# On-chip memory layout of the attention and feed-forward scratch buffers, with one scratch tensor retired

A Trainium2 kernel in raw Bass, reviewed for correctness before it was run.

## The reference

~~~python
import numpy as np
import jax
import jax.numpy as jnp
def _softmax(x, axis=-1):
    return jax.nn.softmax(x, axis=axis)
def _gelu(x):
    return jax.nn.gelu(x, approximate=True)
def _silu(x):
    return jax.nn.silu(x)
def _sigmoid(x):
    return jax.nn.sigmoid(x)
def _layernorm(x, axis=-1, eps=1e-05):
    m = jnp.mean(x, axis=axis, keepdims=True)
    v = jnp.var(x, axis=axis, keepdims=True)
    return (x - m) / jnp.sqrt(v + eps)
def _scatter_add(tgt, idx, src, axis=0):
    return tgt.at[idx].add(src)
def _segment_sum(src, seg, n):
    return jax.ops.segment_sum(src, seg, n)
kernel_name = 'mk_adaln_d1_jaxref_r2_f84720'
def setup_inputs(seed: int=0):
    np.random.seed(seed)
    _w = jnp.asarray
    def _L0_attn_setup():
        import jax, jax.numpy as jnp
        import numpy as np
        EPS_FEAT = 1.0 + 0.0001
        EPS_DEN = 1e-06
        def _linear_attention(x, W_qkv, b_qkv, W_out, b_out, num_heads=16):
            B, L, D = x.shape
            H = num_heads
            E = D // H
            qkv = x @ W_qkv + b_qkv
            q, k, v = jnp.split(qkv, 3, axis=-1)
            q = q.reshape(B, L, H, E)
            k = k.reshape(B, L, H, E)
            v = v.reshape(B, L, H, E)
            q = jax.nn.elu(q * E ** (-0.5)) + EPS_FEAT
            k = jax.nn.elu(k) + EPS_FEAT
            qL = jnp.moveaxis(q, 1, 0)
            kL = jnp.moveaxis(k, 1, 0)
            vL = jnp.moveaxis(v, 1, 0)
            kv0 = jnp.zeros((B, H, E, E), dtype=x.dtype)
            ks0 = jnp.zeros((B, H, E), dtype=x.dtype)
            def step(carry, qkv_t):
                kv_s, k_s = carry
                q_t, k_t, v_t = qkv_t
                kv_s = kv_s + jnp.einsum('bhe,bhf->bhef', k_t, v_t)
                k_s = k_s + k_t
                num = jnp.einsum('bhe,bhef->bhf', q_t, kv_s)
                den = jnp.einsum('bhe,bhe->bh', q_t, k_s)[..., None] + EPS_DEN
                return ((kv_s, k_s), num / den)
            _, out = jax.lax.scan(step, (kv0, ks0), (qL, kL, vL))
            out = jnp.moveaxis(out, 0, 1).reshape(B, L, D)
            return out @ W_out + b_out
        key = jax.random.key(seed)
        k1, k2, k3 = jax.random.split(key, 3)
        B, L, D = (4, 2048, 512)
        x = jax.random.normal(k1, (B, L, D), dtype=jnp.float32)
        W_qkv = jax.random.normal(k2, (D, 3 * D), dtype=jnp.float32) / np.sqrt(D)
        b_qkv = jnp.zeros((3 * D,), dtype=jnp.float32)
        W_out = jax.random.normal(k3, (D, D), dtype=jnp.float32) / np.sqrt(D)
        b_out = jnp.zeros((D,), dtype=jnp.float32)
        return {'x': x, 'W_qkv': W_qkv, 'b_qkv': b_qkv, 'W_out': W_out, 'b_out': b_out}
    _L0_attn_in = _L0_attn_setup()
    def _L0_ffn_setup():
        import jax, jax.numpy as jnp
        import numpy as np
        DIM = 512
        HIDDEN = 1536
        SCALE = 1.0 / 127.0
        def _dequant(w_int, dtype):
            return w_int.astype(dtype) * jnp.asarray(SCALE, dtype)
        key = jax.random.key(seed)
        k_x, k_g, k_u, k_d = jax.random.split(key, 4)
        x = jax.random.normal(k_x, (4, 1024, DIM), dtype=jnp.float32)
        w_gate = jax.random.randint(k_g, (HIDDEN, DIM), -127, 128, dtype=jnp.int32)
        w_up = jax.random.randint(k_u, (HIDDEN, DIM), -127, 128, dtype=jnp.int32)
        w_down = jax.random.randint(k_d, (DIM, HIDDEN), -127, 128, dtype=jnp.int32)
        return {'x': x, 'w_gate': w_gate, 'w_up': w_up, 'w_down': w_down}
    _L0_ffn_in = _L0_ffn_setup()
    _L0_c = _w((lambda *s: np.random.randn(*s).astype(np.float32) * 0.05)(1, 512))
    _L0_wmod = _w((lambda *s: np.random.randn(*s).astype(np.float32) * 0.05)(512, 6 * 512) * 512 ** (-0.5))
    _d = {'L0_attn_x': _L0_attn_in['x'], 'L0_attn_W_qkv': _L0_attn_in['W_qkv'], 'L0_attn_b_qkv': _L0_attn_in['b_qkv'], 'L0_attn_W_out': _L0_attn_in['W_out'], 'L0_attn_b_out': _L0_attn_in['b_out'], 'L0_ffn_w_gate': _L0_ffn_in['w_gate'], 'L0_ffn_w_up': _L0_ffn_in['w_up'], 'L0_ffn_w_down': _L0_ffn_in['w_down'], 'L0_c': _L0_c, 'L0_wmod': _L0_wmod}
    _x0 = _d['L0_attn_x']
    _d['L0_attn_x'] = jax.random.normal(jax.random.fold_in(jax.random.key(seed), 1), (1, 8192, 512), dtype=_x0.dtype)
    del _x0
    return _d
def reference(L0_attn_x, L0_attn_W_qkv, L0_attn_b_qkv, L0_attn_W_out, L0_attn_b_out, L0_ffn_w_gate, L0_ffn_w_up, L0_ffn_w_down, L0_c, L0_wmod):
    def _L0_attn_ref(x, W_qkv, b_qkv, W_out, b_out):
        import jax, jax.numpy as jnp
        import numpy as np
        EPS_FEAT = 1.0 + 0.0001
        EPS_DEN = 1e-06
        def _linear_attention(x, W_qkv, b_qkv, W_out, b_out, num_heads=16):
            B, L, D = x.shape
            H = num_heads
            E = D // H
            qkv = x @ W_qkv + b_qkv
            q, k, v = jnp.split(qkv, 3, axis=-1)
            q = q.reshape(B, L, H, E)
            k = k.reshape(B, L, H, E)
            v = v.reshape(B, L, H, E)
            q = jax.nn.elu(q * E ** (-0.5)) + EPS_FEAT
            k = jax.nn.elu(k) + EPS_FEAT
            qL = jnp.moveaxis(q, 1, 0)
            kL = jnp.moveaxis(k, 1, 0)
            vL = jnp.moveaxis(v, 1, 0)
            kv0 = jnp.zeros((B, H, E, E), dtype=x.dtype)
            ks0 = jnp.zeros((B, H, E), dtype=x.dtype)
            def step(carry, qkv_t):
                kv_s, k_s = carry
                q_t, k_t, v_t = qkv_t
                kv_s = kv_s + jnp.einsum('bhe,bhf->bhef', k_t, v_t)
                k_s = k_s + k_t
                num = jnp.einsum('bhe,bhef->bhf', q_t, kv_s)
                den = jnp.einsum('bhe,bhe->bh', q_t, k_s)[..., None] + EPS_DEN
                return ((kv_s, k_s), num / den)
            _, out = jax.lax.scan(step, (kv0, ks0), (qL, kL, vL))
            out = jnp.moveaxis(out, 0, 1).reshape(B, L, D)
            return out @ W_out + b_out
        return _linear_attention(x, W_qkv, b_qkv, W_out, b_out)
    def _L0_ffn_ref(x, w_gate, w_up, w_down):
        import jax, jax.numpy as jnp
        import numpy as np
        DIM = 512
        HIDDEN = 1536
        SCALE = 1.0 / 127.0
        def _dequant(w_int, dtype):
            return w_int.astype(dtype) * jnp.asarray(SCALE, dtype)
        wg = _dequant(w_gate, x.dtype)
        wu = _dequant(w_up, x.dtype)
        wd = _dequant(w_down, x.dtype)
        gate = jnp.einsum('bsd,hd->bsh', x, wg)
        up = jnp.einsum('bsd,hd->bsh', x, wu)
        h = jax.nn.silu(gate) * up
        return jnp.einsum('bsh,dh->bsd', h, wd)
    x = L0_attn_x
    mod = (_silu(L0_c) @ L0_wmod).reshape(L0_c.shape[0], 6, 1, -1)
    sa, ca, ga, sb, cb, gb = (mod[:, 0], mod[:, 1], mod[:, 2], mod[:, 3], mod[:, 4], mod[:, 5])
    ga = (2 * (ga >= 0) - 1) * jnp.maximum(jnp.abs(ga), 0.25)
    gb = (2 * (gb >= 0) - 1) * jnp.maximum(jnp.abs(gb), 0.25)
    h = _layernorm(x, axis=-1) * (1 + ca) + sa
    x = x + ga * _L0_attn_ref(h, L0_attn_W_qkv, L0_attn_b_qkv, L0_attn_W_out, L0_attn_b_out)
    h = _layernorm(x, axis=-1) * (1 + cb) + sb
    x = x + gb * _L0_ffn_ref(h, L0_ffn_w_gate, L0_ffn_w_up, L0_ffn_w_down)
    return x
_drawn_inputs = setup_inputs
def setup_inputs(seed=0):
    import zlib
    import numpy as np
    out = dict(_drawn_inputs(seed))
    spreads = {'L0_attn_b_qkv': (0.0, 0.1), 'L0_attn_b_out': (0.0, 0.1)}
    factors = {'L0_attn_W_qkv': 4.855}
    for name, (base, spread) in spreads.items():
        noise = np.random.default_rng([zlib.crc32(name.encode()), seed]).standard_normal(out[name].shape)
        drawn = base * np.exp(spread * noise) if base else spread * noise
        out[name] = jnp.asarray(drawn.astype(out[name].dtype))
    for name, factor in factors.items():
        out[name] = (out[name] * factor).astype(out[name].dtype)
    return out
~~~

## The kernel before

This version passed the check below.

Parts that the change does not touch are left out, as marked.

~~~python
from collections import namedtuple
from contextlib import ExitStack
import numpy as np
import concourse.bass as bass
from concourse import mybir
F32 = mybir.dt.float32
F32R = mybir.dt.float32r
I32 = mybir.dt.int32
ALU = mybir.AluOpType
ACT = mybir.ActivationFunctionType
AX = mybir.AxisListType
P = 128
L = 8192
D = 512
HID = 1536
E = 32
C = D // P
HB = HID // P
HPC = P // E
GT = 4
GN = GT * P
NG = L // GN
UNITS = 3 * C
FT = 2 * GT
FG = L // (FT * P)
EPS_LN = 1e-5
EPS_FEAT = 1e-4
EPS_DEN = 1e-6
Q_SCALE = float(E) ** -0.5
EXACT = 1024.0
SA, CA, SB, CB = range(4)
A11, A12, A22, A21, S2, S4, S1, S3 = range(8)
B11, B21, T1, T4, T2, B22, T3 = range(7)
SA_MOD, CA_MOD, GA_MOD, SB_MOD, CB_MOD, GB_MOD = range(6)
W_SCALE = float(np.float32(1.0 / 127.0))
Programs = namedtuple("Programs", "sync gpsimd scalar vector tensor")
Signals = namedtuple("Signals", "wide_ready wd_in xt_ps xf_ready a_ready y_gated y_ready y_out xr_ready state_ready ktok_ready op_ready pj_ready part_out b_ready sum_made b_high")
Shared = namedtuple("Shared", "xg xf h_hi h_lo ring b_hi b_lo full wd silu_sum saved gate h y x_res gb_row pairs sums dn")
Turned = namedtuple("Turned", "kt qt v r_den probs prod turned_prod k_sum a_hi a_lo")
Later = namedtuple("Later", "wd h_hi h_lo y_rows full")
def wait(eng, sem, value):
    if not isinstance(value, int) or value > 0:
        eng.wait_ge(sem, value)
def groups(eng, first, last, body, begin=0):
    for g in range(begin, first):
        body(g, g % 2)
    with eng.Fori(first // 2, last // 2) as pair:
        for parity in range(2):
            body(pair * 2 + parity, parity)
    for g in range(last, NG):
        body(g, g % 2)
def build(nc, x, w_qkv, b_qkv, b_cols, w_out, b_out, c_vec, c_row, w_mod, w_mod_t, ffn_words, out):
    top = ExitStack()
    with top:
        def sem(name):
            return top.enter_context(nc.semaphore(name))
        def sbuf(stack, name, shape, dt=F32):
            return stack.enter_context(nc.sbuf_tensor(name, shape, dt))
        def psum(stack, name, shape):
            return stack.enter_context(nc.psum_tensor(name, shape, F32))
        x_mid = nc.dram_tensor("x_mid", (L, D), F32, kind="Internal").ap()
        gb_dram = nc.dram_tensor("gb_dram", (1, D), F32, kind="Internal").ap()
        downs = nc.dram_tensor("downs", (HB, P, D), F32, kind="Internal").ap()
        parts = nc.dram_tensor("parts", (HB, P, 8, 2, P), F32, kind="Internal").ap()
        ident = sbuf(top, "ident", [P, P])
        mod_col = sbuf(top, "mod_col", [P, 4, C])
        half_neg = sbuf(top, "half_neg", [P, FT])
        wide = sbuf(top, "wide", [1, 1], I32)
        raw = ExitStack()
        for name in ("below_hi", "below_lo"):
            sbuf(raw, name, [P, C, 4 * D])
        full = sbuf(raw, "full", [P, 4 * C, GN])
        wd, h_hi, h_lo = (sbuf(raw, name, [P, HB, D], F32R) for name in ("wd", "h_hi", "h_lo"))
        sbuf(raw, "above_h", [P, D])
        y_rows = sbuf(raw, "y_rows", [P, 2, D])
        raw.close()
        w_hi = sbuf(top, "w_hi", [P, C, 4 * D], F32R)
        w_lo = sbuf(top, "w_lo", [P, C, 4 * D], F32R)
        xt_hi, xt_lo = [None, None], [None, None]
        kt, qt, v, r_den = [None, None], [None, None], [None, None], [None, None]
        for i in range(2):
            xt_hi[i] = sbuf(top, f"xt_hi{i}", [P, C, GN], F32R)
            xt_lo[i] = sbuf(top, f"xt_lo{i}", [P, C, GN], F32R)
        for i in range(2):
            kt[i] = sbuf(top, f"kt{i}", [P, C, GN])
            qt[i] = sbuf(top, f"qt{i}", [P, C, GN])
            v[i] = sbuf(top, f"v{i}", [P, GT, D])
        r_den[1] = sbuf(top, "r_den1", [P, C, GN])
        probs = sbuf(top, "probs", [P, HPC, C * P])
        prod = sbuf(top, "prod", [P, 2, GN])
        turned_prod = sbuf(top, "turned_prod", [P, GN])
        k_sum = sbuf(top, "k_sum", [P, 2, GN])
        a_hi = sbuf(top, "a_hi", [P, D], F32R)
        a_lo = sbuf(top, "a_lo", [P, D], F32R)
        r_den[0] = sbuf(top, "r_den0", [P, C, GN])
        turned = Turned(kt, qt, v, r_den, probs, prod, turned_prod, k_sum, a_hi, a_lo)
        later = Later(wd, h_hi, h_lo, y_rows, full)
        ga_row = sbuf(top, "ga_row", [P, D])
        gabo_row = sbuf(top, "gabo_row", [P, D])
        bv_row = sbuf(top, "bv_row", [P, D])
        qk_bias = sbuf(top, "qk_bias", [P, 2, C])
        qk_neg = sbuf(top, "qk_neg", [P, 2, C])
        causal = sbuf(top, "causal", [P, P])
        den = sbuf(top, "den", [P, C, GN // E])
        den_eps = sbuf(top, "den_eps", [P, C, GN // E])
        r_tok = sbuf(top, "r_tok", [P, 2, C, GN // E])
        c_col = sbuf(top, "c_col", [P, C])
        xg = sbuf(top, "xg", [P, GT, D])
        stats = sbuf(top, "stats", [P, FT, 6])
        mean_var = sbuf(top, "mean_var", [P, FT, 2])
        var_eps = sbuf(top, "var_eps", [P, FT])
        rstd = sbuf(top, "rstd", [P, FT])
        norm = (xg, stats, mean_var, var_eps, rstd, sem("x_in"), sem("ln_chain"), sem("var_ready"),
                sem("rstd_ready"), sem("xn_ready"))
        attn, att, shared = attention(nc, top, sem, sbuf, psum, ident, gb_dram, mod_col, half_neg, w_hi, w_lo, xt_hi, xt_lo,
                                      ga_row, gabo_row, bv_row, qk_bias, qk_neg, causal, den, den_eps, r_tok, c_col, norm, turned, later,
                                      wide, x, w_qkv, b_qkv, b_cols, w_out, b_out, c_vec, c_row, w_mod, w_mod_t, ffn_words,
                                      x_mid, parts, downs)
        ffn = feed_forward(sem, later, ident, mod_col, half_neg, norm, gb_dram, parts, att, shared, x_mid, out)
        block = top.enter_context(nc.Block())
        @block.sync
        def _(sp):
            first_loads, groups_after = ffn.sync(sp)
            attn.sync(sp, first_loads)
            groups_after()
        @block.gpsimd
        def _(pool):
            low, groups_after = ffn.gpsimd(pool)
            groups_after(attn.gpsimd(pool, low))
        @block.scalar
        def _(act):
            high, groups_after = ffn.scalar(act)
            attn.scalar(act, high)
            groups_after()
        @block.vector
        def _(dve):
            sum_of, low, groups_after = ffn.vector(dve)
            groups_after(attn.vector(dve, sum_of, low))
        @block.tensor
        def _(pe):
            last_group, last_projection = attn.tensor(pe)
            pe.wait_ge(att.wide_ready, 1)
            flag = pe.value_load(wide[0:1, 0:1])
            with pe.If(flag < 1):
                first_product, groups_after = ffn.tensor(pe, True, last_projection)
                last_group(first_product)
                groups_after()
            with pe.Else():
                first_product, groups_after = ffn.tensor(pe, False, last_projection)
                last_group(first_product)
                groups_after()
def attention(nc, s, sem, sbuf, psum, ident, gb_dram, mod_col, half_neg, w_hi, w_lo, xt_hi, xt_lo, ga_row,
              gabo_row, bv_row, qk_bias, qk_neg, causal, den, den_eps, r_tok, c_col, norm, turned, later, wide, x, w_qkv, b_qkv,
              b_cols, w_out, b_out, c_vec, c_row, w_mod, w_mod_t, ffn_words, x_mid, parts, downs):
    WQ, WK, WV, WO = 0, D, 2 * D, 3 * D
    xg, stats, mean_var, var_eps, rstd, x_in, ln_chain, var_ready, rstd_ready, xn_ready = norm
    z_exp = sbuf(s, "z_exp", [P, 2, GN])
    z_relu = sbuf(s, "z_relu", [P, 2, GN])
    kt, qt, v, r_den, probs, prod, turned_prod, k_sum, a_hi, a_lo = turned
    xf = sbuf(s, "xf", [P, 2, GN])
    k_past = sbuf(s, "k_past", [P, C])
    kv_diag = sbuf(s, "kv_diag", [P, C, P])
    k_tok = sbuf(s, "k_tok", [P, D])
    a_t = sbuf(s, "a_t", [P, D])
    x_res = sbuf(s, "x_res", [P, 2, D])
    y = sbuf(s, "y", [P, D])
    ones = sbuf(s, "ones_col", [P, 1])
    most = sbuf(s, "most", [P, 3])
    most_of_all = sbuf(s, "most_of_all", [P, 1])
    beyond = sbuf(s, "beyond", [P, 1])
    pj = psum(s, "pj", [P, 2, 512])
    sc = psum(s, "sc", [P, HPC, 512])
    num = psum(s, "num", [P, 512])
    state = psum(s, "state", [P, 512])
    y_bank, turn_bank, x_bank = sc[:, 0, :], sc[:, 1, :], sc[:, 3, :]
    r_heads = r_den[0][:, 0, :]
    init_done, dve_passed = sem("init_done"), sem("dve_passed")
    xr_in, y_out = [sem(f"xr_in{i}") for i in range(2)], [sem(f"y_out{i}") for i in range(2)]
    c_in, qkb_in, bv_in, w_in, wt_in = (sem("c_in"), sem("qkb_in"), sem("bv_in"), [sem(f"w_in{i}") for i in range(4)],
                                        [sem(f"wt_in{i}") for i in range(4)])
    const_done, pool_chain, c_ready, mod_ready, bias_ready = (
        sem("const_done"), sem("pool_chain"), sem("c_ready"), sem("mod_ready"), sem("bias_ready"))
    col_ready, ga_copied, ga_chain, ga_ready = (sem("col_ready"), sem("ga_copied"), sem("ga_chain"), sem("ga_ready"))
    qk_hi, qk_lo, v_hi, v_lo, o_hi, o_lo = (sem("qk_hi"), sem("qk_lo"), sem("v_hi"), sem("v_lo"), sem("o_hi"), sem("o_lo"))
    bo_in, wm_late_in, c_bc_ready, late_mm, late_chain = (
        sem("bo_in"), [sem(f"wm_late_in{i}") for i in range(2)], sem("c_bc_ready"), sem("late_mm"), sem("late_chain"))
    xt_ps, xf_ready, xt_hi_done, xt_lo_done = sem("xt_ps"), sem("xf_ready"), sem("xt_hi_done"), sem("xt_lo_done")
    wd_in = [sem(f"wd_in{i}") for i in range(3)]
    unit_in, down_in, down_float, down_out = [sem(f"unit_in{i}") for i in range(2)], sem("down_in"), sem("down_float"), sem("down_out")
    unit_float, unit_made = [sem(f"unit_float{i}") for i in range(2)], sem("unit_made")
    part_out, made_out = [sem(f"part_out{i}") for i in range(2)], [sem(f"made_out{i}") for i in range(2)]
    b_ready, b_high, sum_made = [sem(f"b_ready{i}") for i in range(7)], sem("b_high"), sem("sum_made")
    most_ready, most_merged, beyond_ready, beyond_ps, wide_ready = (
        sem("most_ready"), sem("most_merged"), sem("beyond_ready"), sem("beyond_ps"), sem("wide_ready"))
    pj_ready, below_ready, relu_ready, exp_ready, phi_ready = (sem("pj_ready"), sem("below_ready"), sem("relu_ready"),
                                                               sem("exp_ready"), sem("phi_ready"))
    v_ready, ksum_ready, prod_ready, prod_turned = sem("v_ready"), sem("ksum_ready"), sem("prod_ready"), sem("prod_turned")
    past_ready, gb_ready, gb_saved = sem("past_ready"), sem("gb_ready"), sem("gb_saved")
    den_ready, den_chain, rden_ready, r_spread = sem("den_ready"), sem("den_chain"), sem("rden_ready"), sem("r_spread")
    sc_ready, probs_ready = sem("sc_ready"), sem("probs_ready")
    num_ready, a_ready, a_hi_ready, a_lo_ready = sem("num_ready"), sem("a_ready"), sem("a_hi_ready"), sem("a_lo_ready")
    kt_ps, ktok_ready, state_ready, kv_ready = sem("kt_ps"), sem("ktok_ready"), sem("state_ready"), sem("kv_ready")
    op_ready, y_gated, xr_ready, y_ready = sem("op_ready"), sem("y_gated"), sem("xr_ready"), sem("y_ready")
    x_groups = x.rearrange("a (g t p) d -> (a g) p t d", t=GT, p=P)
    x_tiles = x.rearrange("a (t p) d -> (a t) p d", p=P)
    mid_tiles = x_mid.rearrange("(t p) d -> t p d", p=P)
    mid_groups = x_mid.rearrange("(g t p) d -> g p t d", t=GT, p=P)
    full = [later.full[:, i, :] for i in range(4 * C)]
    b_lo = [[(xt_hi[0], xt_lo[0], xt_hi[1], xt_lo[1])[i // C][:, i % C, :] for i in (2 * op, 2 * op + 1)] for op in range(7)]
    high = [w[:, k, n * D:(n + 1) * D] for w, ks in ((w_hi, range(C)), (w_lo, range(2))) for k in ks for n in range(2)]
    high += [w_lo[:, 0, 3 * D:], w_lo[:, 1, 3 * D:]]
    b_hi = [high[2 * op:2 * op + 2] for op in range(7)]
    x_full = [full[2 * op:2 * op + 2] for op in range(7)]
    def columns(w, first):
        return [w[:, b // 4, first + b % 4 * P:first + (b % 4 + 1) * P] for b in range(16)]
    blocks = [columns(w_hi, 2 * D), columns(w_lo, 2 * D),
              [w_lo[:, 2 + b // 8, b % 8 * P:(b % 8 + 1) * P] for b in range(16)], columns(w_hi, 3 * D)]
    filled = [w_hi[:, :, 2 * D:3 * D], w_lo[:, :, 2 * D:3 * D], w_lo[:, 2:4, 0:2 * D], w_hi[:, :, 3 * D:]]
    flat_diag = kv_diag[:, :, :].rearrange("p c f -> p (c f)")
    shared = Shared([xg[:, t, :] for t in range(GT)] + [z[:, i, :] for z in (z_exp, z_relu) for i in range(2)],
                    [xf[:, 0, :], xf[:, 1, :], r_den[0][:, 0, :], r_den[0][:, 1, :]],
                    [later.h_hi[:, j, :] for j in range(HB)], [later.h_lo[:, j, :] for j in range(HB)],
                    (blocks, filled), b_hi, b_lo, x_full, [later.wd[:, j, :] for j in range(HB)],
                    [r_den[0][:, 2, :], r_den[0][:, 3, :], bv_row[:, :]], [k_tok[:, :], flat_diag],
                    [k_sum[:, 1, :], gabo_row[:, :]], [later.y_rows[:, i, :] for i in range(2)], [a_t[:, :], y[:, :]],
                    [x_res[:, 0, :], x_res[:, 1, :], full[14], full[15]], ga_row,
                    [sc[:, 2, :], sc[:, 3, :]], [pj[:, 0, :], pj[:, 1, :]],
                    [num[:, :], sc[:, 0, :], sc[:, 1, :], state[:, :]])
    raw_qk = [buf[:, :, :].rearrange("p c n -> p (c n)").rearrange("p (k n) -> p k n", k=2) for buf in (kt[1], qt[1])]
    raw_v, raw_o = v[1], r_den[1]
    wt_sa, wt_ca, wt_sb, wt_cb = kt[0], qt[0], v[0], r_den[0]
    wm_late = (kt[1], qt[1])
    late_bank = tuple(sc[:, i, :] for i in range(2))
    c_bc = k_tok[:, :].rearrange("p (k n) -> p k n", k=C)
    silu_row, junk = a_t, y
    gb_row, ga_sign = a_t, y
    def turn_bank_of(tile):
        return pj[:, 0, :] if isinstance(tile, int) and tile >= (NG - 1) * GT else turn_bank
    def y_bank_of(tile):
        return pj[:, 1, :] if isinstance(tile, int) and (NG - 1) * GT <= tile + 1 < NG * GT else y_bank
    def odd_bank(tile, t):
        if isinstance(tile, int) and tile >= (NG - 1) * GT:
            return turn_bank_of(tile) if t < 3 else sc[:, 0, :]
        return pj[:, (t + 1) % 2, :]
    def num_part(tile, t, c, h):
        to = (h + HPC // 2 * (c % 2)) % HPC
        bank = odd_bank(tile, t) if c % 2 else num
        return bank[to * E:(to + 1) * E, c * P:(c + 1) * P]
    def unit_of(u):
        return (u % 2, u // 2) if u < 2 * C else (2, u - 2 * C)
    def sync(sp, first_loads):
        def load_group(g):
            wait(sp, xt_ps, C * g)
            sp.dma_start(xg[:, :, :], x_groups[g, :, :, :] if isinstance(g, int) else
                         x_groups[bass.ds(g, 1), :, :, :].rearrange("a p t d -> (a p) t d")).then_inc(x_in, 16)
        def load_residual(tile, slot, uses):
            wait(sp, y_out[slot], 16 * uses)
            sp.dma_start(x_res[:, slot, :], x_tiles[tile, :, :] if isinstance(tile, int) else
                         x_tiles[bass.ds(tile, 1), :, :].rearrange("a p d -> (a p) d")).then_inc(xr_in[slot], 16)
        def store(tile, slot):
            wait(sp, y_ready, tile + 1)
            sp.dma_start(mid_tiles[tile, :, :] if isinstance(tile, int) else
                         mid_tiles[bass.ds(tile, 1), :, :].rearrange("a p d -> (a p) d"),
                         x_res[:, slot, :]).then_inc(y_out[slot], 16)
        def load_units(g, parity):
            wait(sp, a_ready, g * GT)
            for k in range(2):
                sp.dma_start(r_den[1 - parity][:, 2 + k, :].bitcast(I32), ffn_words[bass.ds(g * 2 + (k - 4), 1), :, :]
                             .rearrange("a p n -> (a p) n")).then_inc(unit_in[k], 16)
            sp.dma_start(r_den[1 - parity][:, 1, :].bitcast(I32), ffn_words[bass.ds(g + (2 * HB - 2), 1), :, :]
                         .rearrange("a p n -> (a p) n")).then_inc(down_in, 16)
        def store_parts(g, parity, k):
            wait(sp, unit_float[k], g - 1)
            sp.dma_start(parts[bass.ds(g + (-2), 1), :, 0:4, k, :].rearrange("a p o n -> (a p) o n"),
                         r_den[1 - parity][:, 2 + k, :].rearrange("p (o n) -> p o n", o=4)).then_inc(part_out[k], 16)
        def store_down(g, parity):
            wait(sp, down_float, g - 1)
            sp.dma_start(downs[bass.ds(g + (-2), 1), :, :].rearrange("a p n -> (a p) n"),
                         r_den[1 - parity][:, 1, :]).then_inc(down_out, 16)
        def store_made(g, parity, k):
            wait(sp, unit_made, g * 8 + (4 * k - 12))
            sp.dma_start(parts[bass.ds(g + (-2), 1), :, 4:8, k, :].rearrange("a p o n -> (a p) o n"),
                         r_den[1 - parity][:, 2 + k, :].rearrange("p (o n) -> p o n", o=4)).then_inc(made_out[k], 16)
        def load_turned(i, m, to):
            sp.dma_start(to[:, :, :], w_mod_t[m * D:(m + 1) * D, :].rearrange("(c p) k -> p c k", p=P)).then_inc(wt_in[i], 16)
        def load_rows(i, m):
            sp.dma_start(wm_late[i][:, :, :],
                         w_mod[:, m * D:(m + 1) * D].rearrange("(c p) n -> p c n", p=P)).then_inc(wm_late_in[i], 16)
        sp.dma_start(silu_row[:, :], c_row.broadcast_to([P, D])).then_inc(c_in, 16)
        sp.dma_start(c_col[:, :], c_vec).then_inc(c_in, 16)
        load_turned(0, SA_MOD, wt_sa)
        load_turned(1, CA_MOD, wt_ca)
        for i in range(2):
            sp.dma_start(raw_qk[i], w_qkv[2 * i * P:2 * (i + 1) * P, 0:2 * D].rearrange("(k p) n -> p k n", p=P)).then_inc(w_in[i], 16)
        sp.dma_start(qk_bias[:, :, :].rearrange("p a c -> p (a c)"), b_cols[:, 0:2 * C]).then_inc(qkb_in, 16)
        sp.dma_start(raw_v[:, :, :], w_qkv[:, WV:WV + D].rearrange("(k p) n -> p k n", p=P)).then_inc(w_in[2], 16)
        sp.dma_start(bv_row[:, :], b_qkv[2 * D:3 * D].rearrange("(a n) -> a n", a=1).broadcast_to([P, D])).then_inc(bv_in, 16)
        load_group(1)
        load_turned(2, SB_MOD, wt_sb)
        load_turned(3, CB_MOD, wt_cb)
        sp.dma_start(raw_o[:, :, :], w_out.rearrange("(k p) n -> p k n", p=P)).then_inc(w_in[3], 16)
        sp.dma_start(gabo_row[:, :], b_out.rearrange("(a n) -> a n", a=1).broadcast_to([P, D])).then_inc(bo_in, 16)
        sp.wait_ge(qk_lo, 2)
        load_rows(0, GA_MOD)
        sp.wait_ge(qk_lo, 4)
        load_rows(1, GB_MOD)
        sp.wait_ge(gb_ready, 1)
        sp.dma_start(gb_dram, gb_row[0:1, :]).then_inc(gb_saved, 16)
        def group(g, parity):
            if not isinstance(g, int):
                load_units(g, parity)
            if not isinstance(g, int) or g + 2 < NG:
                load_group(g + 2)
            else:
                half = g + 2 - NG
                for slot in range(2):
                    sp.wait_ge(y_out[slot], 16 * GT // 2 * (half + 1))
                sp.wait_ge(xt_ps, C * (NG + half))
                sp.dma_start(xg[:, :, :], mid_groups[half, :, :, :]).then_inc(x_in, 16)
            for t in range(GT):
                tile = g * GT + t
                if not isinstance(g, int) and t == 3:
                    store_made(g, parity, 1)
                load_residual(tile, t % 2, g * 2 + t // 2)
                if isinstance(g, int) and g == NG - 1 and t == 0:
                    sp.wait_ge(pj_ready, NG * UNITS)
                    first_loads(range(1))
                if isinstance(g, int) and g == NG - 1 and t == 3:
                    first_loads(range(1, 3))
                    sp.wait_ge(state_ready, (NG - 1) * GT)
                    sp.wait_ge(down_out, 16 * HB)
                    for j in range(HB):
                        sp.dma_start(later.wd[:, j, :].bitcast(F32), downs[j, :, :]).then_inc(wd_in[j // C], 16)
                if not isinstance(tile, int) or tile > 0:
                    store(tile - 1, (t + 1) % 2)
                if not isinstance(g, int) and t > 0:
                    if t == 2:
                        store_made(g, parity, 0)
                    if t < 3:
                        store_parts(g, parity, t - 1)
                    if t == 1:
                        store_down(g, parity)
        groups(sp, 2, NG - 2, group)
        store(NG * GT - 1, 1)
    def gpsimd(pool, low):
        def rstd_of(g):
            wait(pool, var_ready, g + 1)
            pool.tensor_tensor(out=rstd[:, 0:GT], in0=var_eps[:, 0:GT], in1=half_neg[:, 0:GT], op=ALU.pow).then_inc(rstd_ready, 1)
        def q_times_sum(g, parity, c):
            wait(pool, ksum_ready, g * C + c + 1)
            wait(pool, phi_ready, g * 2 * C + 2 * c + 2)
            wait(pool, den_ready, g * C + c - 1)
            pool.tensor_tensor(out=prod[:, c % 2, :], in0=k_sum[:, c % 2, :], in1=qt[parity][:, c, :],
                               op=ALU.mult).then_inc(prod_ready, 1)
        def a_low(tile):
            wait(pool, a_hi_ready, tile + 1)
            pool.tensor_tensor(out=a_lo[:, :], in0=a_t[:, :], in1=a_hi[:, :].bitcast(F32),
                               op=ALU.subtract).then_inc(a_lo_ready, 1)
        def add_bias(tile, slot, uses):
# ... lines 360 to 367 left out
        def make_parts(g, parity, k):
            wait(pool, part_out[k], g * 16 + (-16))
            made = g * 8 + (4 * k - 16)
            a11, a12, a22, a21 = (r_den[1 - parity][:, 2 + k, i * P:(i + 1) * P] for i in range(4))
            pool.tensor_tensor(out=a22, in0=a21, in1=a22, op=ALU.add).then_inc(unit_made, 1)
            pool.tensor_tensor(out=a21, in0=a11, in1=a21, op=ALU.subtract).then_inc(unit_made, 1)
# ... lines 374 to 469 left out
    def scalar(act, high):
# ... lines 471 to 508 left out
        def a_high(tile):
            wait(act, a_ready, tile + 1)
            wait(act, op_ready, tile)
            act.activation(a_hi[:, :], a_t[:, :], ACT.Copy).then_inc(a_hi_ready, 1)
        def unit_to_float(g, parity, k):
            wait(act, most_ready, g * 3 + (2 * k - 4))
            buf = r_den[1 - parity][:, 2 + k, :]
            act.activation(buf, buf.bitcast(I32), ACT.Copy).then_inc(unit_float[k], 1)
        def down_to_float(g, parity):
            wait(act, most_ready, g * 3 + (-3))
            buf = r_den[1 - parity][:, 1, :]
            act.activation(buf, buf.bitcast(I32), ACT.Copy).then_inc(down_float, 1)
        def high_part(raw_w, i, at, hi_done, k):
# ... lines 522 to 627 left out
    def vector(dve, sum_of, low):
# ... lines 629 to 651 left out
        def a_low(tile):
            dve.wait_ge(a_hi_ready, tile + 1)
            dve.tensor_tensor(out=a_lo[:, :], in0=a_t[:, :], in1=a_hi[:, :].bitcast(F32),
                              op=ALU.subtract).then_inc(a_lo_ready, 1)
        def xt_low(g, parity, c):
# ... lines 657 to 661 left out
        def feature(g, parity, n):
            kind, c = unit_of(n)
            to = (kt, qt)[kind][parity]
            wait(dve, exp_ready, g * 2 * C + n + 1)
            dve.scalar_tensor_tensor(to[:, c, :], z_relu[:, n % 2, :], EPS_FEAT, z_exp[:, n % 2, :],
                                     ALU.add, ALU.add).then_inc(phi_ready, 1)
            if kind == 0:
# ... lines 669 to 671 left out
                wait(dve, past_ready, (g - 1) * C + c + 1)
                dve.tensor_tensor_scan(k_sum[:, c % 2, :], to[:, c, :], to[:, c, :],
                                       0.0 if first else k_past[:, c:c + 1],
                                       ALU.add, ALU.bypass).then_inc(ksum_ready, 1)
                wait(dve, ksum_ready, g * C + c + 1)
                dve.tensor_copy(k_past[:, c:c + 1], k_sum[:, c % 2, GN - 1:GN]).then_inc(past_ready, 1)
        def v_rows(g, parity, t):
            wait(dve, pj_ready, g * UNITS + 2 * C + t + 1)
            dve.tensor_tensor(out=v[parity][:, t, :], in0=pj[:, t % 2, :], in1=bv_row[:, :],
                              op=ALU.add).then_inc(v_ready, 1)
        def den_of(g, c):
            wait(dve, prod_ready, g * C + c + 1)
            dve.tensor_reduce(den[:, c, :], prod[:, c % 2, :].rearrange("p (b i) -> p b i", i=E), AX.X, ALU.add,
                              apply_transpose=True).then_inc(den_ready, 1)
        def recip(g, parity):
# ... lines 687 to 700 left out
        def mask(tile):
            wait(dve, sc_ready, tile + 1)
            for h in range(HPC):
                dve.tensor_tensor(out=probs[:, h, :].rearrange("p (c i) -> p c i", c=C),
                                  in0=sc[:, h, :].rearrange("p (c i) -> p c i", c=C),
                                  in1=causal[:, :].rearrange("p (a i) -> p a i", a=1).broadcast_to([P, C, P]),
# ... lines 707 to 802 left out
        def ahead_of_last(g, parity):
# ... lines 804 to 828 left out
            if looped:
                word_size(g * 3 + (-6), 0, r_den[other][:, 2, :], (unit_in[0], g * 16 + (-16)))
            gate_last(g, 1)
            if looped:
                word_size(g * 3 + (-5), 1, r_den[other][:, 1, :], (down_in, g * 16 + (-16)))
            feature(n, other, 4)
            norm_x(g + 2)
# ... lines 836 to 845 left out
            if looped:
                word_size(g * 3 + (-4), 2, r_den[other][:, 3, :], (unit_in[1], g * 16 + (-16)))
            divide(g * GT + 2, g, parity, 2)
            xt_low(g + 2, parity, 1)
# ... lines 850 to 905 left out
    def tensor(pe):
# ... lines 907 to 949 left out
        def scores(tile, g, parity, t):
# ... lines 951 to 961 left out
            for c in range(C):
                for h in range(HPC):
                    rows = slice(h * E, (h + 1) * E)
                    mm = pe.matmul(sc[:, h, c * P:(c + 1) * P], kt[parity][rows, c, cols], qt[parity][rows, c, cols],
                                   start=True, stop=True)
            mm.then_inc(sc_ready, 1)
        def k_turn(tile, parity, t):
# ... lines 969 to 973 left out
            for c in range(C):
                mm = pe.transpose(turn_bank_of(tile)[:, c * P:(c + 1) * P], kt[parity][:, c, t * P:(t + 1) * P], ident[:, :])
            mm.then_inc(kt_ps, 1)
        def numerators(tile, g, parity, t):
# ... lines 978 to 987 left out
            for c in range(C):
                for h in range(HPC):
                    rows = slice(h * E, (h + 1) * E)
                    pe.matmul(num_part(tile, t, c, h), kv_diag[rows, c, rows], qt[parity][rows, c, t * P:(t + 1) * P],
                              start=(c < 2), stop=False, skip_group_check=True)
            wait(pe, v_ready, g * C + t + 1)
            wait(pe, probs_ready, (tile + 1) * HPC)
            for c in range(C):
                for h in range(HPC):
                    f = c * P + h * E
                    mm = pe.matmul(num_part(tile, t, c, h), v[parity][:, t, f:f + E],
                                   probs[:, h, c * P:(c + 1) * P], start=False, stop=(c >= 2),
                                   skip_group_check=True)
            mm.then_inc(num_ready, 1)
# ... lines 1002 to 1009 left out
        def out_project(tile):
# ... lines 1011 to 1015 left out
            elif tile + 1 < NG * GT:
                pe.wait_ge(y_gated, tile)
            passes = [(a, w, c) for a, w in ((a_hi, w_hi), (a_hi, w_lo), (a_lo, w_hi)) for c in range(C)]
            for i, (a, w, c) in enumerate(passes):
                mm = pe.matmul(y_bank_of(tile), a[:, c * P:(c + 1) * P], w[:, c, WO:WO + D],
# ... lines 1021 to 1730 left out
_INS = ["L0_attn_x", "L0_attn_W_qkv", "L0_attn_b_qkv", "L0_attn_W_out", "L0_attn_b_out",
        "L0_c", "L0_wmod"]
_TURNED = ("L0_c",)
# ... lines 1734 to 1738 left out
def kernel(**inputs):
# ... lines 1740 to 1743 left out
    for name in _INS:
# ... lines 1745 to 1757 left out
        for label, a in layouts:
            arrays[label] = np.ascontiguousarray(a)
            args.append(nc.dram_tensor(label, a.shape, mybir.dt.from_np(a.dtype), kind="ExternalInput").ap())
    a = np.ascontiguousarray(word_blocks(inputs["L0_ffn_w_gate"], inputs["L0_ffn_w_up"], inputs["L0_ffn_w_down"]))
    arrays["in_ffn_words"] = a
    args.append(nc.dram_tensor("in_ffn_words", a.shape, mybir.dt.from_np(a.dtype), kind="ExternalInput").ap())
    out = nc.dram_tensor("out", (1, L, D), F32, kind="ExternalOutput").ap()
# ... lines 1765 to 1768 left out
~~~

## The change

The denominators are now reduced straight from `prod` with `apply_transpose=True`, so the intermediate tensor `turned_prod` has no reader left. The change drops it from the allocation list, from the `Turned` tuple and from the unpacking in `attention`. This frees 2 KiB per partition and leaves every instruction and semaphore as it was.

~~~diff
--- before.py
+++ after.py
@@ -35,9 +35,9 @@
 W_SCALE = float(np.float32(1.0 / 127.0))
 Programs = namedtuple("Programs", "sync gpsimd scalar vector tensor")
 Signals = namedtuple("Signals", "wide_ready wd_in xt_ps xf_ready a_ready y_gated y_ready y_out xr_ready state_ready ktok_ready op_ready pj_ready part_out b_ready sum_made b_high")
 Shared = namedtuple("Shared", "xg xf h_hi h_lo ring b_hi b_lo full wd silu_sum saved gate h y x_res gb_row pairs sums dn")
-Turned = namedtuple("Turned", "kt qt v r_den probs prod turned_prod k_sum a_hi a_lo")
+Turned = namedtuple("Turned", "kt qt v r_den probs prod k_sum a_hi a_lo")
 Later = namedtuple("Later", "wd h_hi h_lo y_rows full")
 def wait(eng, sem, value):
     if not isinstance(value, int) or value > 0:
         eng.wait_ge(sem, value)
@@ -87,14 +87,13 @@
             v[i] = sbuf(top, f"v{i}", [P, GT, D])
         r_den[1] = sbuf(top, "r_den1", [P, C, GN])
         probs = sbuf(top, "probs", [P, HPC, C * P])
         prod = sbuf(top, "prod", [P, 2, GN])
-        turned_prod = sbuf(top, "turned_prod", [P, GN])
         k_sum = sbuf(top, "k_sum", [P, 2, GN])
         a_hi = sbuf(top, "a_hi", [P, D], F32R)
         a_lo = sbuf(top, "a_lo", [P, D], F32R)
         r_den[0] = sbuf(top, "r_den0", [P, C, GN])
-        turned = Turned(kt, qt, v, r_den, probs, prod, turned_prod, k_sum, a_hi, a_lo)
+        turned = Turned(kt, qt, v, r_den, probs, prod, k_sum, a_hi, a_lo)
         later = Later(wd, h_hi, h_lo, y_rows, full)
         ga_row = sbuf(top, "ga_row", [P, D])
         gabo_row = sbuf(top, "gabo_row", [P, D])
         bv_row = sbuf(top, "bv_row", [P, D])
@@ -155,9 +154,9 @@
     WQ, WK, WV, WO = 0, D, 2 * D, 3 * D
     xg, stats, mean_var, var_eps, rstd, x_in, ln_chain, var_ready, rstd_ready, xn_ready = norm
     z_exp = sbuf(s, "z_exp", [P, 2, GN])
     z_relu = sbuf(s, "z_relu", [P, 2, GN])
-    kt, qt, v, r_den, probs, prod, turned_prod, k_sum, a_hi, a_lo = turned
+    kt, qt, v, r_den, probs, prod, k_sum, a_hi, a_lo = turned
     xf = sbuf(s, "xf", [P, 2, GN])
     k_past = sbuf(s, "k_past", [P, C])
     kv_diag = sbuf(s, "kv_diag", [P, C, P])
     k_tok = sbuf(s, "k_tok", [P, D])
~~~

## The check

The check is the build for the chip, then a run in the instruction-level simulator with its race detector on. The run must end, and the outputs must be finite and agree with the reference within bounds. The ways it can end:

A. it passes
B. a data race: two accesses to the same memory (SBUF, PSUM or DRAM) that nothing orders, a PSUM bank conflict among them
C. a semaphore race: a wait that different increments can meet, or an increment or clear that is not ordered with a wait and can change what the wait sees
D. deadlock or hang: instructions wait on each other for ever, whether the build finds the cycle, the simulator stops, or the run times out
E. NaN or inf turns up in an output or on the way
F. wrong values: finite, but they differ from the reference by more than the check allows
G. a read of memory that was never written or still holds another tile's data, or an access out of bounds
H. the build refuses the kernel: no space, an operand or instruction that the hardware rules do not allow, or a check of the builder such as low-precision accumulation
I. the chip stops the program with an error

## The review, before the run

No instruction, wait or increment changes. What changes is addresses, and this kernel relies on them: tensors under `raw` are allocated, `raw.close()` frees them, and the attention tensors are laid over the same bytes. `Shared` then uses both sets of names in the feed-forward part.

**Name use.** `den_of` reads `prod[:, c % 2, :]` directly, and `q_times_sum` frees its slot through `den_ready`. No visible line reads `turned_prod`. A hidden use would raise a NameError; that looks unlikely.

**Layout, in units of 2 KiB per partition, counted after `below_hi` and `below_lo`.** The later names are fixed:
- `full` 0–16, `wd` 16–28, `h_hi` 28–40, `h_lo` 40–52
- `above_h` 52–53, `y_rows` 53–55

Attention names before the change:
- `xt_*` 0–16; `kt0`, `qt0`, `v0` 16–28; `kt1`, `qt1`, `v1` 28–40
- `r_den1` 40–44, `probs` 44–48, `prod` 48–50, `turned_prod` 50–51
- `k_sum` 51–53, `a_hi` 53–54, `a_lo` 54–55, `r_den0` 55–59

So `h_lo` ended inside `k_sum`, at the end of row 0. The placeholder `above_h` covered exactly `k_sum[:, 1, :]`. `y_rows` covered `a_hi` and `a_lo`, and `r_den0` lay beyond all of them. The unused tensor was the spacer that made this fit.

After the change, everything from `k_sum` onward moves down by one unit:
- `k_sum` 50–52, `a_hi` 52–53, `a_lo` 53–54, `r_den0` 54–58

The `raw` list did not move with it. Two pairs of feed-forward buffers now share bytes.

1. `shared.gate[0]` is `k_sum[:, 1, :]`, at 51–52. `later.h_lo[:, 11, :]` is also 51–52. The gate scratch now lies on the low part of the last hidden block, a tensor-engine operand.
2. `shared.h[1]` is `later.y_rows[:, 1, :]`, at 54–55. `shared.xf[2]` is `r_den[0][:, 0, :]`, also 54–55. The hidden scratch now lies on a buffer for the turned input.

**What orders these pairs.** No semaphore was added for them, and the existing protocol was written for disjoint buffers. `xf` should be filled for the next token group as the current one drains, while `h[1]` is still being made and split into high and low. `h_lo[11]` must live from the last hidden block until its down product has read it, while `gate[0]` is rewritten for other products. Transitive ordering through PSUM banks may cover some of these accesses. It would have to cover both pairs in every direction, over `FG` = 8 groups. The race detector should report one before outputs are compared. If accidental ordering hides it, overwritten operands would still tend to give wrong values.

**The attention-to-feed-forward handover.** `a_lo` now meets `y_rows[0]` instead of `y_rows[1]`. The last projection reads `a_hi` and `a_lo` in one chain, so one guard probably covers both. `a_hi` now lies on the unused placeholder.

**Found safe.**
- `wd`, `h_hi`, `full`, `b_hi` and `b_lo` lie before the removed tensor, so their overlays keep their offsets.
- Attention tensors do not overlap one another; they only shift.
- Semaphore counts are unchanged, so no new deadlock or semaphore race arises.
- Space use falls. All shifted tensors are fp32-sized and move by one whole 2 KiB unit, so alignment holds.
- The tuple fields, constructor and unpacking all lost the same name at the same position.
- PSUM is untouched.

**Least trusted place:** the overlay between the `raw` list (`h_lo`, `above_h`, `y_rows`) and the sequence `prod`, `k_sum`, `a_hi`, `a_lo`, `r_den[0]`. `above_h` should have been removed or the spacer kept, and the hidden feed-forward code cannot tell that its buffers now coincide.

Chances: A 4%, B 80%, C 1%, D 1%, E 2%, F 9%, G 1%, H 2%, I 0%.

Forecast: B

## The result

The version read memory that it had not written, or went out of bounds.

~~~text
RuntimeError: Attempt to read data for sbuf tensor y_rows (id: 17) accessed memory that's potentially conflicting with
  - r_den0 (line 58, 
~~~

## The repair

A later version passed the same check. Against the failing version:

~~~diff
--- before.py
+++ after.py
@@ -82,18 +82,19 @@
             xt_hi[i] = sbuf(top, f"xt_hi{i}", [P, C, GN], F32R)
             xt_lo[i] = sbuf(top, f"xt_lo{i}", [P, C, GN], F32R)
         for i in range(2):
             kt[i] = sbuf(top, f"kt{i}", [P, C, GN])
             qt[i] = sbuf(top, f"qt{i}", [P, C, GN])
             v[i] = sbuf(top, f"v{i}", [P, GT, D])
         r_den[1] = sbuf(top, "r_den1", [P, C, GN])
         probs = sbuf(top, "probs", [P, HPC, C * P])
         prod = sbuf(top, "prod", [P, 2, GN])
+        sbuf(top, "unused_row", [P, GN])
         k_sum = sbuf(top, "k_sum", [P, 2, GN])
         a_hi = sbuf(top, "a_hi", [P, D], F32R)
         a_lo = sbuf(top, "a_lo", [P, D], F32R)
         r_den[0] = sbuf(top, "r_den0", [P, C, GN])
         turned = Turned(kt, qt, v, r_den, probs, prod, k_sum, a_hi, a_lo)
         later = Later(wd, h_hi, h_lo, y_rows, full)
         ga_row = sbuf(top, "ga_row", [P, D])
         gabo_row = sbuf(top, "gabo_row", [P, D])
         bv_row = sbuf(top, "bv_row", [P, D])
~~~

## Why

The fault is the deletion of `turned_prod = sbuf(top, "turned_prod", [P, GN])`. Nothing visible read that tensor, but it held 2 KiB per partition in the middle of an overlay. `raw.close()` releases `full`, `wd`, `h_hi`, `h_lo`, `above_h` and `y_rows`, and the attention tensors are then allocated over the same bytes. Both sets of names are handed on in `Shared(...)`, so the offsets of one list against the other carry meaning.

Offsets below are in units of 2 KiB per partition, counted from the end of `below_hi` and `below_lo`.

| tensor | before | after |
|---|---|---|
| `h_lo` | 40–52 | 40–52 |
| `above_h` | 52–53 | 52–53 |
| `y_rows` | 53–55 | 53–55 |
| `prod` | 48–50 | 48–50 |
| `turned_prod` | 50–51 | none |
| `k_sum` | 51–53 | 50–52 |
| `a_hi` | 53–54 | 52–53 |
| `a_lo` | 54–55 | 53–54 |
| `r_den0` | 55–59 | 54–58 |

Before the change, `y_rows` lay exactly on `a_hi` and `a_lo`, and `r_den0` began where `y_rows` ended. Afterwards `r_den0` starts one unit lower, so `y_rows[:, 1, :]` and `r_den[0][:, 0, :]` are the same bytes.

Both are handed to the feed-forward part. The field `h` is `[later.y_rows[:, i, :] for i in range(2)]`, and the field `xf` contains `r_den[0][:, 0, :]`. The tool's message names this pair: a read through `y_rows` met memory that it ties to `r_den0`. No other part of `r_den0` reaches `y_rows`, so the read touched row 1. An order that fits is a write through `y_rows`, then a write through `r_den0`, then the refused read.

A second pair collides by the same shift. `k_sum[:, 1, :]`, which is `gate[0]`, moves to 51–52, the bytes of `h_lo[:, 11, :]`. The printed part of the message does not name it.

The repair is the single line `sbuf(top, "unused_row", [P, GN])` between `prod` and `k_sum`. `GN` is 512 and the dtype is fp32, so it takes the same 2 KiB in the same position. Every later tensor returns to the address it had in the version that passed. Both collisions are gone, so this is a cure and not a silencing of the check. The price is the 2 KiB that the change had saved. Dropping `turned_prod` from `Turned`, its constructor and its unpacking has nothing to do with the failure; the passing version keeps those edits.

The evidence does not settle which instruction made the read, nor whether `r_den0` had last been written as `xf[2]` or under an attention name such as `r_heads`. The feed-forward lines are left out and the message is cut off within its first entry. Whether the `gate[0]` pair would also have failed is not run.

## On a chip

Harm is likely: the two names share physical SBUF bytes, so a write to `xf[2]` would replace `h[1]`, or the reverse, and if the replaced bytes are read afterwards the result would be wrong values. This rests on the address arithmetic from the code and on the tool's word "potentially". The feed-forward order that would prove it is in lines left out, and no chip was run.

## The review in hindsight

The review named the cause, and its second pair is the one the tool reported: `h[1]` in `y_rows` against `r_den[0][:, 0, :]`. The layout list in 2 KiB units decided it. The letter was wrong: it forecast B and gave G only 1%.

The step that failed is "The race detector should report one before outputs are compared." It was assumed without checking that ordering would be the first thing to object. The simulator also refuses a read like this one, of bytes that still belong to another tensor, and that test needs no race. `y_rows` and `r_den0` are separate tensors over the same bytes, so a read through one name of bytes last written through the other is refused even when semaphores order the two perfectly.

One suggestion was also wrong: "`above_h` should have been removed or the spacer kept". Removing `above_h` would put `y_rows` at 52–54 and clear `r_den0`, but by the review's own numbers `k_sum[:, 1, :]` at 51–52 would still lie on `h_lo[:, 11, :]`. Of the two suggestions, keeping the space is the one that cures both pairs.

## What to carry to other kernels

Before deleting an unused tensor from a kernel that lays one allocation list over another, write out the offsets of both lists: the dead tensor may be a spacer. Check every pair of names that are used in the same phase, not only the neighbours of the deleted line. If the space must stay, keep it as an allocation whose name says so. When two tensors share bytes, expect the simulator's refusal of a read through the wrong name as well as a race report.
